# A change to a kernel

A Trainium2 kernel in raw Bass. Each change is traced through the code before it is run; then its result is given, and at the end why.

## The inputs

From the reference program:

~~~python
kernel_name = 'mk_prb_d1_jaxref_r8_709e4a'
_drawn_inputs = setup_inputs
def setup_inputs(seed: int=0):
    np.random.seed(seed)
    _w = jnp.asarray
    def _L0_attn_setup():
        import jax, jax.numpy as jnp
        import numpy as np
        B, S, D = (4, 256, 256)
        H, HD = (16, 128)
        key = jax.random.key(seed)
        ks = jax.random.split(key, 5)
        sd = 1.0 / np.sqrt(D)
        return {'hidden_states': jax.random.normal(ks[0], (B, S, D), dtype=jnp.float32), 'Wq': jax.random.uniform(ks[1], (D, H * HD), jnp.float32, -sd, sd), 'Wk': jax.random.uniform(ks[2], (D, H * HD), jnp.float32, -sd, sd), 'Wv': jax.random.uniform(ks[3], (D, H * HD), jnp.float32, -sd, sd), 'Wo': jax.random.uniform(ks[4], (H * HD, D), jnp.float32, -sd, sd)}
    _L0_attn_in = _L0_attn_setup()
    def _L0_ffn_setup():
        import jax, jax.numpy as jnp
        import numpy as np
        HID = 256
        INTER = 1024
        NEXP = 8
        TOPK = 2
        EPS = 1e-05
        def _mock_fused_moe(x, selected_experts, routing_weights, expert_weight):
            y = jnp.einsum('bsh,hd->bsd', x, expert_weight)
            scale = routing_weights.sum(axis=-1, keepdims=True)
            return y * scale
        key = jax.random.key(seed)
        ks = jax.random.split(key, 6)
        s = lambda fan_in: 1.0 / np.sqrt(fan_in)
        return {'hidden_states': jax.random.normal(ks[0], (4, 512, HID), dtype=jnp.float32), 'gate_w': jax.random.uniform(ks[1], (HID, NEXP), jnp.float32, -s(HID), s(HID)), 'up_w': jax.random.uniform(ks[2], (HID, INTER), jnp.float32, -s(HID), s(HID)), 'down_w': jax.random.uniform(ks[3], (INTER, HID), jnp.float32, -s(INTER), s(INTER)), 'expert_weight': jax.random.normal(ks[4], (HID, HID), dtype=jnp.float32), 'ln_gamma': jnp.ones((HID,), jnp.float32), 'ln_beta': jnp.zeros((HID,), jnp.float32)}
    _L0_ffn_in = _L0_ffn_setup()
    _d = {'L0_attn_hidden_states': _L0_attn_in['hidden_states'], 'L0_attn_Wq': _L0_attn_in['Wq'], 'L0_attn_Wk': _L0_attn_in['Wk'], 'L0_attn_Wv': _L0_attn_in['Wv'], 'L0_attn_Wo': _L0_attn_in['Wo'], 'L0_ffn_gate_w': _L0_ffn_in['gate_w'], 'L0_ffn_up_w': _L0_ffn_in['up_w'], 'L0_ffn_down_w': _L0_ffn_in['down_w'], 'L0_ffn_expert_weight': _L0_ffn_in['expert_weight'], 'L0_ffn_ln_gamma': _L0_ffn_in['ln_gamma'], 'L0_ffn_ln_beta': _L0_ffn_in['ln_beta']}
    _x0 = _d['L0_attn_hidden_states']
    _d['L0_attn_hidden_states'] = jax.random.normal(jax.random.fold_in(jax.random.key(seed), 1), (4, 1024, 256), dtype=_x0.dtype)
    del _x0
    return _d
def setup_inputs(seed=0):
    import zlib
    import numpy as np
    out = dict(_drawn_inputs(seed))
    spreads = {'L0_ffn_ln_gamma': (1.0, 0.2), 'L0_ffn_ln_beta': (0.0, 0.1)}
    factors = {}
    for name, (base, spread) in spreads.items():
        noise = np.random.default_rng([zlib.crc32(name.encode()), seed]).standard_normal(out[name].shape)
        drawn = base * np.exp(spread * noise) if base else spread * noise
        out[name] = jnp.asarray(drawn.astype(out[name].dtype))
    for name, factor in factors.items():
        out[name] = (out[name] * factor).astype(out[name].dtype)
    return out
~~~

## The kernel

This version passes the check below. Parts that the changes do not touch are left out, as marked.

~~~python
from contextlib import ExitStack
import concourse.bass as bass
from concourse import mybir
F32 = mybir.dt.float32
F32R = mybir.dt.float32r
BF16 = mybir.dt.bfloat16
I32 = mybir.dt.int32
ALU = mybir.AluOpType
ACT = mybir.ActivationFunctionType
AX = mybir.AxisListType
P = 128
EPS = 1e-5
MASKED = -1e30
RSQRT_GUESS = float(0x5F3759DF)
NEWTON = 3
TILES = 16
SLOTS = 24
UNITS = 12
HALVES = 4
WO_UNITS = 8
PARTS = 4
SLOT_BEGIN = [0, 4, 12, 16, 24]
PART_QK0, PART_QK1, PART_V, PART_O = range(4)
PROJ_BANK, SPARE0, SPARE1, TURN0, TURN1 = range(5)
SPARES = (SPARE0, SPARE1)
def step_order(last):
    scores = {0: [4, 5], 1: [6], 2: [7], 4: [8], 5: [9], 6: [10], 8: [11],
              12: [12, 13], 13: [14], 14: [15], 16: [16], 17: [17], 18: [18], 19: [19]}
    weights = {0: PART_QK0, 3: PART_O, 6: PART_QK1, 9: PART_V}
    units = {3: [("proj", 0, PROJ_BANK), ("proj", 1, SPARE0)], 4: [("proj", 2, SPARE1)],
             7: [("wo", 0, PROJ_BANK)], 9: [("wo", 1, SPARE0)], 10: [("proj", 3, SPARE1)],
             13: [("wo", 2, PROJ_BANK)], 14: [("proj", 4, PROJ_BANK)],
             15: [("proj", 5, SPARE0), ("wo", 3, PROJ_BANK)], 16: [("proj", 6, SPARE1)],
             18: [("wo", 4, PROJ_BANK)], 20: [("wo", 5, SPARE0)],
             21: [("proj", 7, SPARE1)], 22: [("proj", 8, PROJ_BANK)], 23: [("proj", 9, SPARE1)]}
    if last:
        norms = {s: [("stats", i, None)] for i, s in enumerate((5, 7, 8, 12))}
        norms |= {16: [("normed", 0, None)], 17: [("normed", 1, None)], 18: [("xturn", 0, SPARE1)], 19: [("xturn", 1, SPARE0)]}
        moved = {13: [], 14: [], 15: [("wo", 2, PROJ_BANK), ("wo", 3, SPARE0)]}
        units = {s: moved.get(s, units.get(s, [])) + norms.get(s, []) for s in range(SLOTS)}
    order = [("turn", 0, None)]
    for s in range(SLOTS):
        first, end = s in SLOT_BEGIN, s + 1 in SLOT_BEGIN
        now = [q for q in scores.get(s, []) if not (last and q >= TILES)]
        order += [("scores", q, None) for q in now]
        order += [u for u in units.get(s, []) if not (last and u[0] == "proj")]
        if first:
            order += [("exp", q, None) for q in now[:1]]
            order.append(("turn", s + 1, None))
# ... lines 50 to 55 left out
        order.append(("pv", s, None))
        if end:
            order.append(("out", SLOT_BEGIN.index(s + 1) - 1, None))
    if not last:
        return order + [("proj", 10, SPARE0), ("proj", 11, PROJ_BANK), ("wo", 6, SPARE1), ("wo", 7, TURN1)]
    return order + [("xturn", 2, SPARE1), ("xturn", 3, PROJ_BANK), ("wo", 6, SPARE0), ("wo", 7, TURN0)]
FIRST_ORDER = [("proj", 0), ("proj", 1), ("stats", 2), ("proj", 2), ("stats", 3), ("proj", 3),
               ("scores", 0), ("exp", 0), ("proj", 4), ("scores", 1), ("exp", 1), ("proj", 5),
               ("scores", 2), ("exp", 2), ("proj", 6), ("scores", 3), ("exp", 3), ("proj", 7),
               ("proj", 8), ("normed", 1), ("proj", 9), ("proj", 10), ("proj", 11)]
def layer_kernel(nc, x, wq, wk, wv, wo, gate_w, up_w, down_w, expert_w, gamma, beta, out):
    B, S, D = x.shape
    HEADS_D = wq.shape[1]
    INTER = up_w.shape[1]
    EXPERTS = gate_w.shape[1]
    KT = D // P
    NT = S // P
    CH = 512
    NC = S // CH
    TPC = CH // P
    IT = INTER // P
    PAIRS = HEADS_D // (2 * P)
    SCALE = float(P) ** -0.5
    GW = D + EXPERTS
    assert (D, S, KT, NT, NC, IT) == (256, 1024, 2, 8, 2, 8)
    x_v = x.rearrange("b (t p) d -> b p t d", p=P)
# ... lines 82 to 86 left out
    with ExitStack() as ctx:
        def sb(name, shape, dt=F32):
            return ctx.enter_context(nc.sbuf_tensor(name, shape, dt))
        def bank(name, n=1):
            return ctx.enter_context(nc.psum_tensor(name, [P, 512 * n], F32))
        def sem(name):
            return ctx.enter_context(nc.semaphore(name))
        xT_hi, xT_lo = (sb(f"xT_{h}", [P, KT, S], F32R) for h in ("hi", "lo"))
# ... lines 95 to 101 left out
        hid_hi = [shared[:, 8192 * c:8192 * c + 4096].rearrange("p (i s) -> p i s", i=IT) for c in range(NC)]
        hid_lo = [shared[:, 8192 * c + 4096:8192 * c + 8192].rearrange("p (i s) -> p i s", i=IT) for c in range(NC)]
        prob = [sb("prob0", [P, TPC, CH]), sb("prob1", [P, TPC, S])]
        xn = prob[0][:, :, :].rearrange("p r (a d) -> p (r a) d", a=2)
        hid = prob[1][:, :, :].rearrange("p r (a s) -> p (r a) s", a=2)
        pT_hi, pT_lo = (sb(f"pT_{h}", [P, 3, CH], F32R) for h in ("hi", "lo"))
        pD_hi, pD_lo = (sb(f"pD_{h}", [P, 2 * P], F32R) for h in ("hi", "lo"))
        w_raw = sb("w_raw", [P, PARTS, 512])
        w_hi, w_lo = (sb(f"w_{h}", [P, PARTS, 512], F32R) for h in ("hi", "lo"))
        up_hi, up_lo = (sb(f"up_{h}", [P, KT, INTER], F32R) for h in ("hi", "lo"))
        down_hi, down_lo = (sb(f"down_{h}", [P, IT, D], F32R) for h in ("hi", "lo"))
        eg_hi, eg_lo = (sb(f"eg_{h}", [P, KT, GW], F32R) for h in ("hi", "lo"))
        up_raw = prob[1][:, 0:2, :]
        down_raw = prob[1][:, 2:4, :].rearrange("p r (a n) -> p (r a) n", n=D)
        acc = sb("acc", [P, NT, D])
        eg_raw = acc[:, :, :].rearrange("p t d -> p (t d)")[:, 0:KT * GW].rearrange("p (k n) -> p k n", k=KT)
        xin = sb("xin", [P, NT, D])
        y = sb("y", [P, NT, D])
        gamma_b, beta_b = sb("gamma_b", [P, D]), sb("beta_b", [P, D])
        ident = sb("ident", [P, P])
        ident_bf, mask_bf = sb("ident_bf", [P, P], BF16), sb("mask_bf", [P, P], BF16)
        stats = sb("stats", [P, NT, 6])
        mean, var, rstd, tmp, half = (sb(n, [P, NT]) for n in ("mean", "var", "rstd", "tmp", "half"))
        halves, three_halves = sb("halves", [P, NT]), sb("three_halves", [P, NT])
        mean_x, rstd_x = sb("mean_x", [P, NT]), sb("rstd_x", [P, NT])
        top8 = sb("top8", [P, NT, 8])
        top2 = sb("top2", [P, NT])
# ... lines 129 to 131 left out
        ps_out, ps_proj = bank("ps_out"), bank("ps_proj")
        banks = [ps_scores[0][:, 0:512], ps_scores[0][:, 512:1024], ps_scores[1][:, 0:512],
                 ps_scores[1][:, 512:1024], ps_turn[0][:, :], ps_turn[1][:, :], ps_out[:, :], ps_proj[:, :]]
        unit_banks = [banks[7], banks[1], banks[3], banks[4], banks[5]]
        s_const = sem("constants_made")
        s_fraw = sem("ffn_weights_loaded")
        s_fhi, s_flo = sem("ffn_weights_hi"), sem("ffn_weights_lo")
        s_xin = sem("x_loaded")
        s_raw = [sem(f"weights_loaded{p}") for p in range(PARTS)]
        s_whi, s_wlo = ([sem(f"weights_{h}{p}") for p in range(PARTS)] for h in ("hi", "lo"))
        s_dve = sem("vector_chain")
        s_xn, s_xt, s_xthi, s_xtlo = sem("xn_made"), sem("xT_made"), sem("xT_hi_made"), sem("xT_lo_made")
        s_up, s_relu, s_hid, s_hhi, s_hlo = sem("up_done"), sem("relu_made"), sem("hid_made"), sem("hid_hi_made"), sem("hid_lo_made")
        s_dn, s_y, s_yn = sem("down_done"), sem("y_made"), sem("y_normed")
        s_stats, s_moments = sem("statistics_made"), sem("moments_made")
        s_pool, s_fin = sem("pool_chain"), sem("ffn_added")
        s_proj, s_projhi, s_projlo = sem("proj_done"), sem("proj_hi_made"), sem("proj_lo_made")
        s_sc, s_max, s_exp, s_rcp = (sem(n) for n in ("scores_done", "max_made", "exp_made", "rcp_made"))
        s_pt, s_pthi, s_ptlo, s_pv = sem("turned"), sem("pT_hi_made"), sem("pT_lo_made"), sem("pv_done")
        s_othi, s_otlo = sem("oT_hi_made"), sem("oT_lo_made")
        s_wo, s_acc, s_out = sem("wo_done"), sem("acc_added"), sem("acc_loaded_or_stored")
        MOMENTS = 4 + 4 * NEWTON
        CHAIN = 2 * NT
        POOL_CHAIN = 3 * MOMENTS + 2 * NT
        def tile_of(q):
            h = q // 4
            return h, h % 2, (h // 2) % 2, q % 4, 4 * (h % 2) + q % 4
# ... lines 159 to 169 left out
        def wo_tiles(i):
            t = 4 * (i // 2 % 2) + 2 * (i % 2)
            return t, t + 1
# ... lines 173 to 178 left out
        @block.sync
        def _(sp):
            sp.dma_start(xin[:, :, :], x_v[0]).then_inc(s_xin, 16)
            sp.dma_start(up_raw, up_w.rearrange("(k p) n -> p k n", p=P)).then_inc(s_fraw, 16)
            sp.dma_start(down_raw, down_w.rearrange("(k p) n -> p k n", p=P)).then_inc(s_fraw, 16)
            sp.dma_start(eg_raw[:, :, 0:D], expert_w.rearrange("(k p) n -> p k n", p=P)).then_inc(s_out, 16)
            with nc.allow_non_contiguous_dma(reason="rows of 8 gate weights"):
                sp.dma_start(eg_raw[:, :, D:GW], gate_w.rearrange("(k p) n -> p k n", p=P)).then_inc(s_out, 16)
            sp.dma_start(gamma_b[:, :], gamma.rearrange("(a d) -> a d", a=1).broadcast_to([P, D])).then_inc(s_fraw, 16)
            sp.dma_start(beta_b[:, :], beta.rearrange("(a d) -> a d", a=1).broadcast_to([P, D])).then_inc(s_fraw, 16)
            with sp.Fori(0, B) as b:
                with sp.Fori(0, PAIRS) as g:
                    n = b * PAIRS + g
                    for h, part in ((0, PART_QK0), (1, PART_QK1)):
                        raw = w_raw[:, part, :].rearrange("p (m k c) -> p m k c", m=2, k=KT)
                        sp.wait_ge(s_wlo[part], n + 1)
                        sp.dma_start(raw[:, 0], wq_v[g, h]).then_inc(s_raw[part], 16)
                        sp.dma_start(raw[:, 1], wk_v[g, h]).then_inc(s_raw[part], 16)
                    sp.wait_ge(s_wlo[PART_V], n + 1)
                    sp.dma_start(w_raw[:, PART_V, :].rearrange("p (k c) -> p k c", k=KT), wv_v[g]).then_inc(s_raw[PART_V], 16)
                    sp.wait_ge(s_wlo[PART_O], n + 1)
                    sp.dma_start(w_raw[:, PART_O, :].rearrange("p (s c) -> p s c", s=2), wo_v[g]).then_inc(s_raw[PART_O], 16)
                sp.wait_ge(s_fin, b * NT + NT)
                sp.dma_start(xin[:, :, :], x_v[(b + 1) % B]).then_inc(s_xin, 16)
        @block.gpsimd
        def _(pool):
            for part in range(PARTS):
# ... lines 206 to 217 left out
            def split_lo(n, part):
                pool.wait_ge(s_whi[part], n + 1)
                pool.tensor_tensor(w_lo[:, part, :], w_raw[:, part, :], w_hi[:, part, :], ALU.subtract).then_inc(s_wlo[part], 1)
            before, done = 3 + MOMENTS, [3]
            def link(b, ins):
                done[0] += 1
                ins.then_inc(s_pool, 1)
                pool.wait_ge(s_pool, done[0] if b is None else b * POOL_CHAIN + before + done[0])
            def moments(b, lo, k, mean, rstd):
                ts = slice(lo, lo + k)
                st = stats[:, ts, :]
                link(b, pool.tensor_tensor(tmp[:, ts], st[:, :, 1], st[:, :, 4], ALU.subtract))
# ... lines 230 to 244 left out
                        link(b, ins)
                ins.then_inc(s_moments, 1)
            pool.wait_ge(s_stats, 1)
            moments(None, 0, NT, mean_x, rstd_x)
            pool.wait_ge(s_fraw, 64)
            with pool.Fori(0, B) as b:
                for part in (PART_QK0, PART_QK1, PART_V):
                    split_lo(b * PAIRS, part)
                done[0] = 0
                for t in range(NT):
                    if t % TPC == 0:
                        pool.wait_ge(s_stats, b * 3 + 2 + t // TPC)
                        moments(b, t, TPC, mean, rstd)
                    pool.wait_ge(s_yn, b * NT + t + 1)
                    link(b, pool.tensor_tensor(y[:, t, :], y[:, t, :], gamma_b[:, :], ALU.mult))
                    link(b, pool.tensor_tensor(y[:, t, :], y[:, t, :], beta_b[:, :], ALU.add))
                    if t == 0:
                        pool.wait_ge(s_out, b * 16 + 32)
                        pool.wait_ge(s_flo, 3)
                    pool.tensor_tensor(acc[:, t, :], y[:, t, :], xin[:, t, :], ALU.add).then_inc(s_fin, 1)
                with pool.Fori(0, PAIRS - 1) as g:
                    n = b * PAIRS + g
                    split_lo(n + 1, PART_QK0)
                    split_lo(n, PART_O)
                    split_lo(n + 1, PART_QK1)
                    split_lo(n + 1, PART_V)
                split_lo(b * PAIRS + PAIRS - 1, PART_O)
                pool.wait_ge(s_stats, b * 3 + 4)
                moments(b, 0, NT, mean_x, rstd_x)
                assert done[0] == POOL_CHAIN
        @block.tensor
        def _(pe):
            def three(ps, w_parts, m_parts, first, final):
                for i, (a, c) in enumerate(((0, 1), (1, 0), (0, 0))):
                    mm = pe.matmul(ps, w_parts[a], m_parts[c], start=first and i == 0, stop=final and i == 2)
                return mm
            def xT(k, lo, n):
                return xT_hi[:, k, lo:lo + n], xT_lo[:, k, lo:lo + n]
# ... lines 283 to 305 left out
                pe.matmul(ps[:, qs], ident_bf[:, :], mask_bf[:, :], start=False, stop=True).then_inc(s_sc, 1)
            def step(b, n, last):
                free = {PROJ_BANK: (s_projlo, n * UNITS + UNITS), SPARE0: (s_projlo, n * UNITS + UNITS - 1), SPARE1: (s_acc, n * WO_UNITS + 1),
                        TURN0: (s_ptlo, n * SLOTS + SLOTS - 1), TURN1: (s_ptlo, n * SLOTS + SLOTS)}
                for kind, i, where in step_order(last):
                    if kind == "scores":
                        if i == 8:
# ... lines 313 to 364 left out
                        pe.wait_ge(*free[where])
                        x_transposed(unit_banks[where], b + 1, i)
                        free[where] = (s_xtlo, b * 4 + 4 + i + 1)
            def x_transposed(ps, b, g):
                pe.wait_ge(s_xn, b * NT + TPC * (g // 2 + 1))
                for r in range(TPC):
                    mm = pe.transpose(ps[:, r * P:(r + 1) * P], xn[:, TPC * (g // 2) + r, (g % 2) * P:(g % 2 + 1) * P], ident[:, :])
                mm.then_inc(s_xt, 1)
            pe.wait_ge(s_const, 2)
            for g in range(4):
                x_transposed(banks[4 + g], 0, g)
            with pe.Fori(0, B) as b:
                n0 = b * PAIRS
                pe.wait_ge(s_acc, n0 * WO_UNITS + 1)
                pe.wait_ge(s_flo, 1)
                for e in range(NC * IT):
                    c, i = e // IT, e % IT
                    if i == 0:
                        pe.wait_ge(s_xtlo, b * 4 + 2 * (c + 1))
                    if e >= 4:
                        pe.wait_ge(s_relu, b * 16 + e - 3)
                    for k in range(KT):
                        w = slice(i * P, (i + 1) * P)
                        mm = three(banks[e % 4], (up_hi[:, k, w], up_lo[:, k, w]), xT(k, c * CH, CH), k == 0, k == KT - 1)
                    mm.then_inc(s_up, 1)
                for t in range(NT):
                    c = t // TPC
                    toks = slice((t % TPC) * P, (t % TPC + 1) * P)
                    if t == 0:
                        pe.wait_ge(s_relu, b * 16 + 16)
                        pe.wait_ge(s_flo, 3)
                    if t >= 2:
                        pe.wait_ge(s_y, b * NT + t - 1)
                    for k in range(KT):
                        three(banks[2 + t % 2][:, 0:GW], xT(k, t * P, P), (eg_hi[:, k, :], eg_lo[:, k, :]), k == 0, k == KT - 1)
                    if t % TPC == 0:
                        pe.wait_ge(s_hlo, b * 16 + 8 * (c + 1))
                    for i in range(IT):
                        mm = three(banks[t % 2][:, 0:D], (hid_hi[c][:, i, toks], hid_lo[c][:, i, toks]),
                                   (down_hi[:, i, :], down_lo[:, i, :]), i == 0, i == IT - 1)
                    mm.then_inc(s_dn, 1)
                for kind, i in FIRST_ORDER:
# ... lines 407 to 423 left out
        def _(act):
            def hi(dst, src, scale=1.0):
                return act.activation(dst, src, ACT.Copy, scale=scale)
            def weights_hi(n, part):
                act.wait_ge(s_raw[part], n * (32 if part <= PART_QK1 else 16) + (32 if part <= PART_QK1 else 16))
                hi(w_hi[:, part, :], w_raw[:, part, :]).then_inc(s_whi[part], 1)
# ... lines 430 to 439 left out
            def step(b, n, last):
                for kind, i, where in step_order(last):
                    if kind == "exp":
                        exp(n, i)
                    elif kind == "turn":
                        dst, _, at = turned(i)
                        act.wait_ge(s_pt, n * SLOTS + i + 1)
                        hi(dst, ps_turn[i % 2][:, at:CH]).then_inc(s_pthi, 1)
                    elif kind == "out":
                        act.wait_ge(s_pv, n * SLOTS + SLOT_BEGIN[i + 1])
                        hi(oT_hi[:, i // 2, (i % 2) * CH:(i % 2 + 1) * CH], ps_out[:, :]).then_inc(s_othi, 1)
                    elif kind == "weights":
                        if i == PART_O:
                            act.wait_ge(s_acc, n * WO_UNITS + 1)
                        weights_hi(n if i == PART_O else n + 1, i)
                    elif kind == "proj":
                        proj_hi(unit_banks[where], n + 1, i)
                    elif kind == "xturn":
                        x_hi(unit_banks[where], b + 1, i)
            def x_hi(ps, b, g):
                act.wait_ge(s_xt, b * 4 + g + 1)
                hi(xT_hi[:, g % 2, (g // 2) * CH:(g // 2 + 1) * CH], ps).then_inc(s_xthi, 1)
            act.wait_ge(s_fraw, 64)
            act.wait_ge(s_out, 32)
            hi(up_hi[:, :, :], up_raw).then_inc(s_fhi, 1)
            hi(down_hi[:, :, :], down_raw).then_inc(s_fhi, 1)
            hi(eg_hi[:, :, :], eg_raw).then_inc(s_fhi, 1)
            for g in range(4):
                x_hi(banks[4 + g], 0, g)
            act.wait_ge(s_flo, 3)
            with act.Fori(0, B) as b:
                n0 = b * PAIRS
                for part in (PART_QK0, PART_QK1, PART_V):
                    weights_hi(n0, part)
                def hidden_hi(e):
                    act.wait_ge(s_hid, b * 16 + e + 1)
                    hi(hid_hi[e // IT][:, e % IT, :], hid[:, e % IT, :]).then_inc(s_hhi, 1)
# ... lines 477 to 480 left out
                    act.activation(hid[:, e % IT, :], banks[e % 4], ACT.Relu).then_inc(s_relu, 1)
                    if e > 0:
                        hidden_hi(e - 1)
                hidden_hi(NC * IT - 1)
                for kind, i in FIRST_ORDER:
                    if kind == "exp":
                        exp(n0, i)
# ... lines 488 to 496 left out
        def _(dve):
# ... lines 498 to 510 left out
            def step(b, n, last):
                for kind, i, where in step_order(last):
# ... lines 513 to 532 left out
                            last_add = dve.scalar_tensor_tensor(out=acc[:, t, :], in0=unit_banks[where][:, a * D:(a + 1) * D],
                                                                scalar=prob_rcp[:, q:q + 1], in1=acc[:, t, :], op0=ALU.mult, op1=ALU.add)
                        last_add.then_inc(s_acc, 1)
                    elif kind == "stats":
                        if i == 0:
                            dve.wait_ge(s_xin, b * 16 + 32)
                        ins = statistics(xin, 2 * i)
                        if i == NT // 2 - 1:
                            ins.then_inc(s_stats, 1)
                    elif kind == "normed":
                        if i == 0:
                            dve.wait_ge(s_moments, b * 3 + 4)
                        normed(i)
                    elif kind == "xturn":
                        x_lo(unit_banks[where], b + 1, i)
            dve.memset(ps_out[:, 0:1], 0.0).then_inc(s_otlo, 1)
            dve.memset(ps_proj[:, 0:1], 0.0).then_inc(s_acc, 1)
            dve.memset(pD_hi[:, 0:P].bitcast(F32), 0.0).then_inc(s_dve, 1)
            dve.memset(pD_lo[:, 0:P].bitcast(F32), 0.0).then_inc(s_dve, 1)
            before, done = 2, [2]
            def link(b, ins):
                done[0] += 1
                ins.then_inc(s_dve, 1)
                dve.wait_ge(s_dve, done[0] if b is None else b * CHAIN + before + done[0])
            def statistics(src, t):
                dve.bn_stats(stats[:, t, :], src[:, t, :])
                return dve.bn_stats(stats[:, t + 1, :], src[:, t + 1, :])
            def normed(half_of_tiles):
                for t in range(TPC * half_of_tiles, TPC * (half_of_tiles + 1)):
                    dve.tensor_scalar(xn[:, t, :], xin[:, t, :], mean_x[:, t:t + 1], rstd_x[:, t:t + 1],
                                      ALU.subtract, ALU.mult).then_inc(s_xn, 1)
            def x_lo(ps, b, g):
                dst = slice((g // 2) * CH, (g // 2 + 1) * CH)
                dve.wait_ge(s_xthi, b * 4 + g + 1)
                dve.tensor_tensor(xT_lo[:, g % 2, dst], ps, xT_hi[:, g % 2, dst], ALU.subtract).then_inc(s_xtlo, 1)
            dve.wait_ge(s_xin, 16)
            for i in range(NT // 2):
                last = statistics(xin, 2 * i)
            last.then_inc(s_stats, 1)
            for i, (raw, h_, l_) in enumerate(((up_raw, up_hi, up_lo), (down_raw, down_hi, down_lo), (eg_raw, eg_hi, eg_lo))):
                dve.wait_ge(s_fhi, i + 1)
                dve.tensor_tensor(l_[:, :, :], raw, h_[:, :, :], ALU.subtract).then_inc(s_flo, 1)
            dve.wait_ge(s_moments, 1)
            normed(0)
            normed(1)
            for g in range(4):
                x_lo(banks[4 + g], 0, g)
            with dve.Fori(0, B) as b:
                n0 = b * PAIRS
                done[0] = 0
                def feed_forward_sum(t):
                    dve.wait_ge(s_dn, b * NT + t + 1)
                    dve.tensor_copy(y[:, t, :], banks[t % 2][:, 0:D])
                    link(b, dve.max(top8[:, t, :], banks[2 + t % 2][:, D:GW]))
                    link(b, dve.tensor_tensor(top2[:, t:t + 1], top8[:, t, 0:1], top8[:, t, 1:2], ALU.add))
                    dve.scalar_tensor_tensor(out=y[:, t, :], in0=banks[2 + t % 2][:, 0:D], scalar=top2[:, t:t + 1], in1=y[:, t, :],
                                             op0=ALU.mult, op1=ALU.add).then_inc(s_y, 1)
                def normed_y(c):
                    dve.wait_ge(s_moments, b * 3 + 2 + c)
                    for t in range(TPC * c, TPC * (c + 1)):
                        dve.tensor_scalar(y[:, t, :], y[:, t, :], mean[:, t:t + 1], rstd[:, t:t + 1],
                                          ALU.subtract, ALU.mult).then_inc(s_yn, 1)
                def hidden_lo(e):
                    dve.wait_ge(s_hhi, b * 16 + e + 1)
                    dve.tensor_tensor(hid_lo[e // IT][:, e % IT, :], hid[:, e % IT, :], hid_hi[e // IT][:, e % IT, :],
                                      ALU.subtract).then_inc(s_hlo, 1)
# ... lines 599 to 602 left out
                    if e > 0:
                        hidden_lo(e - 1)
                hidden_lo(NC * IT - 1)
                for t in range(NT):
                    feed_forward_sum(t)
                    if t == TPC - 1 or t == NT - 1:
                        dve.wait_ge(s_y, b * NT + t + 1)
                    if t == TPC - 1:
                        statistics(y, 0)
                        statistics(y, 2).then_inc(s_stats, 1)
                    if t == 5:
                        normed_y(0)
                for kind, i in FIRST_ORDER:
                    if kind == "scores":
                        maximum(n0, i)
                    elif kind == "proj":
                        proj_lo(banks[4 + i % 4], n0, i)
                    elif kind == "stats":
                        ins = statistics(y, 2 * i)
                        if i == NT // 2 - 1:
                            ins.then_inc(s_stats, 1)
                    elif kind == "normed":
                        normed_y(i)
                with dve.Fori(0, PAIRS - 1) as g:
                    step(b, b * PAIRS + g, False)
                step(b, b * PAIRS + PAIRS - 1, True)
                assert done[0] == CHAIN
_INS = ["L0_attn_hidden_states", "L0_attn_Wq", "L0_attn_Wk", "L0_attn_Wv", "L0_attn_Wo", "L0_ffn_gate_w",
        "L0_ffn_up_w", "L0_ffn_down_w", "L0_ffn_expert_weight", "L0_ffn_ln_gamma", "L0_ffn_ln_beta"]
def kernel(**inputs):
# ... lines 633 to 638 left out
    for name in _INS:
        a = _np.ascontiguousarray(inputs[name])
        arrays[f"in_{name}_dram"] = a
        args.append(nc.dram_tensor(f"in_{name}_dram", a.shape, _mybir.dt.from_np(a.dtype), kind="ExternalInput").ap())
    shape = inputs[_INS[0]].shape
    out = nc.dram_tensor("out_0_dram", shape, _mybir.dt.float32, kind="ExternalOutput").ap()
# ... lines 645 to 648 left out
~~~

## The check

Each version is built for the chip and then run in the instruction-level simulator with its race detector on. The run must end, and the outputs must be finite and agree with the reference within bounds. A version can fail by a data race, a semaphore race, a deadlock, NaN or inf, wrong values, a read of memory that it has not written, or a refusal by the build. The simulator fills memory that was never written with NaN and refuses most reads of bytes that still belong to an earlier tile.

## Change 1, to the kernel above

~~~diff
--- before.py
+++ after.py
@@ -21,7 +21,7 @@
 PARTS = 4
 SLOT_BEGIN = [0, 4, 12, 16, 24]
 PART_QK0, PART_QK1, PART_V, PART_O = range(4)
-PROJ_BANK, SPARE0, SPARE1, TURN0, TURN1 = range(5)
+PROJ_BANK, SPARE0, SPARE1, TURN1 = range(4)
 SPARES = (SPARE0, SPARE1)
 def step_order(last):
     scores = {0: [4, 5], 1: [6], 2: [7], 4: [8], 5: [9], 6: [10], 8: [11],
@@ -34,16 +34,14 @@
              18: [("wo", 4, PROJ_BANK)], 20: [("wo", 5, SPARE0)],
              21: [("proj", 7, SPARE1)], 22: [("proj", 8, PROJ_BANK)], 23: [("proj", 9, SPARE1)]}
     if last:
-        norms = {s: [("stats", i, None)] for i, s in enumerate((5, 7, 8, 12))}
-        norms |= {16: [("normed", 0, None)], 17: [("normed", 1, None)], 18: [("xturn", 0, SPARE1)], 19: [("xturn", 1, SPARE0)]}
-        moved = {13: [], 14: [], 15: [("wo", 2, PROJ_BANK), ("wo", 3, SPARE0)]}
-        units = {s: moved.get(s, units.get(s, [])) + norms.get(s, []) for s in range(SLOTS)}
+        units = {s: [u if u[0] != "proj" else ("xturn", u[1], u[2]) if u[1] < 4 else ("expert", u[1] - 4, u[2])
+                     for u in some] for s, some in units.items()}
     order = [("turn", 0, None)]
     for s in range(SLOTS):
         first, end = s in SLOT_BEGIN, s + 1 in SLOT_BEGIN
         now = [q for q in scores.get(s, []) if not (last and q >= TILES)]
         order += [("scores", q, None) for q in now]
-        order += [u for u in units.get(s, []) if not (last and u[0] == "proj")]
+        order += units.get(s, [])
         if first:
             order += [("exp", q, None) for q in now[:1]]
             order.append(("turn", s + 1, None))
@@ -56,9 +54,11 @@
         order.append(("pv", s, None))
         if end:
             order.append(("out", SLOT_BEGIN.index(s + 1) - 1, None))
-    if not last:
-        return order + [("proj", 10, SPARE0), ("proj", 11, PROJ_BANK), ("wo", 6, SPARE1), ("wo", 7, TURN1)]
-    return order + [("xturn", 2, SPARE1), ("xturn", 3, PROJ_BANK), ("wo", 6, SPARE0), ("wo", 7, TURN0)]
+    if last:
+        order += [("expert", 6, SPARE0), ("expert", 7, PROJ_BANK)]
+    else:
+        order += [("proj", 10, SPARE0), ("proj", 11, PROJ_BANK)]
+    return order + [("wo", 6, SPARE1), ("wo", 7, TURN1)]
 FIRST_ORDER = [("proj", 0), ("proj", 1), ("stats", 2), ("proj", 2), ("stats", 3), ("proj", 3),
                ("scores", 0), ("exp", 0), ("proj", 4), ("scores", 1), ("exp", 1), ("proj", 5),
                ("scores", 2), ("exp", 2), ("proj", 6), ("scores", 3), ("exp", 3), ("proj", 7),
@@ -102,7 +102,6 @@
         hid_hi = [shared[:, 8192 * c:8192 * c + 4096].rearrange("p (i s) -> p i s", i=IT) for c in range(NC)]
         hid_lo = [shared[:, 8192 * c + 4096:8192 * c + 8192].rearrange("p (i s) -> p i s", i=IT) for c in range(NC)]
         prob = [sb("prob0", [P, TPC, CH]), sb("prob1", [P, TPC, S])]
-        xn = prob[0][:, :, :].rearrange("p r (a d) -> p (r a) d", a=2)
         hid = prob[1][:, :, :].rearrange("p r (a s) -> p (r a) s", a=2)
         pT_hi, pT_lo = (sb(f"pT_{h}", [P, 3, CH], F32R) for h in ("hi", "lo"))
         pD_hi, pD_lo = (sb(f"pD_{h}", [P, 2 * P], F32R) for h in ("hi", "lo"))
@@ -120,7 +119,7 @@
         gamma_b, beta_b = sb("gamma_b", [P, D]), sb("beta_b", [P, D])
         ident = sb("ident", [P, P])
         ident_bf, mask_bf = sb("ident_bf", [P, P], BF16), sb("mask_bf", [P, P], BF16)
-        stats = sb("stats", [P, NT, 6])
+        stats, stats_x = sb("stats", [P, NT, 6]), sb("stats_x", [P, NT, 6])
         mean, var, rstd, tmp, half = (sb(n, [P, NT]) for n in ("mean", "var", "rstd", "tmp", "half"))
         halves, three_halves = sb("halves", [P, NT]), sb("three_halves", [P, NT])
         mean_x, rstd_x = sb("mean_x", [P, NT]), sb("rstd_x", [P, NT])
@@ -132,9 +131,9 @@
         ps_out, ps_proj = bank("ps_out"), bank("ps_proj")
         banks = [ps_scores[0][:, 0:512], ps_scores[0][:, 512:1024], ps_scores[1][:, 0:512],
                  ps_scores[1][:, 512:1024], ps_turn[0][:, :], ps_turn[1][:, :], ps_out[:, :], ps_proj[:, :]]
-        unit_banks = [banks[7], banks[1], banks[3], banks[4], banks[5]]
+        unit_banks = [banks[7], banks[1], banks[3], banks[5]]
         s_const = sem("constants_made")
-        s_fraw = sem("ffn_weights_loaded")
+        s_upraw, s_downraw, s_gamma = sem("up_loaded"), sem("down_loaded"), sem("gamma_beta_loaded")
         s_fhi, s_flo = sem("ffn_weights_hi"), sem("ffn_weights_lo")
         s_xin = sem("x_loaded")
         s_raw = [sem(f"weights_loaded{p}") for p in range(PARTS)]
@@ -142,16 +141,17 @@
         s_dve = sem("vector_chain")
         s_xn, s_xt, s_xthi, s_xtlo = sem("xn_made"), sem("xT_made"), sem("xT_hi_made"), sem("xT_lo_made")
         s_up, s_relu, s_hid, s_hhi, s_hlo = sem("up_done"), sem("relu_made"), sem("hid_made"), sem("hid_hi_made"), sem("hid_lo_made")
-        s_dn, s_y, s_yn = sem("down_done"), sem("y_made"), sem("y_normed")
+        s_eg, s_egread = sem("expert_done"), sem("expert_read")
+        s_dn, s_top2, s_y, s_yn = sem("down_done"), sem("top2_made"), sem("y_made"), sem("y_normed")
         s_stats, s_moments = sem("statistics_made"), sem("moments_made")
         s_pool, s_fin = sem("pool_chain"), sem("ffn_added")
         s_proj, s_projhi, s_projlo = sem("proj_done"), sem("proj_hi_made"), sem("proj_lo_made")
         s_sc, s_max, s_exp, s_rcp = (sem(n) for n in ("scores_done", "max_made", "exp_made", "rcp_made"))
         s_pt, s_pthi, s_ptlo, s_pv = sem("turned"), sem("pT_hi_made"), sem("pT_lo_made"), sem("pv_done")
         s_othi, s_otlo = sem("oT_hi_made"), sem("oT_lo_made")
-        s_wo, s_acc, s_out = sem("wo_done"), sem("acc_added"), sem("acc_loaded_or_stored")
+        s_accx = sem("acc_is_x")
+        s_wo, s_acc, s_out = sem("wo_done"), sem("acc_added"), sem("expert_loaded_acc_stored")
         MOMENTS = 4 + 4 * NEWTON
-        CHAIN = 2 * NT
         POOL_CHAIN = 3 * MOMENTS + 2 * NT
         def tile_of(q):
             h = q // 4
@@ -179,13 +179,15 @@
         @block.sync
         def _(sp):
             sp.dma_start(xin[:, :, :], x_v[0]).then_inc(s_xin, 16)
-            sp.dma_start(up_raw, up_w.rearrange("(k p) n -> p k n", p=P)).then_inc(s_fraw, 16)
-            sp.dma_start(down_raw, down_w.rearrange("(k p) n -> p k n", p=P)).then_inc(s_fraw, 16)
             sp.dma_start(eg_raw[:, :, 0:D], expert_w.rearrange("(k p) n -> p k n", p=P)).then_inc(s_out, 16)
             with nc.allow_non_contiguous_dma(reason="rows of 8 gate weights"):
                 sp.dma_start(eg_raw[:, :, D:GW], gate_w.rearrange("(k p) n -> p k n", p=P)).then_inc(s_out, 16)
-            sp.dma_start(gamma_b[:, :], gamma.rearrange("(a d) -> a d", a=1).broadcast_to([P, D])).then_inc(s_fraw, 16)
-            sp.dma_start(beta_b[:, :], beta.rearrange("(a d) -> a d", a=1).broadcast_to([P, D])).then_inc(s_fraw, 16)
+            sp.dma_start(up_raw, up_w.rearrange("(k p) n -> p k n", p=P)).then_inc(s_upraw, 16)
+            sp.dma_start(down_raw, down_w.rearrange("(k p) n -> p k n", p=P)).then_inc(s_downraw, 16)
+            sp.dma_start(gamma_b[:, :], gamma.rearrange("(a d) -> a d", a=1).broadcast_to([P, D])).then_inc(s_gamma, 16)
+            sp.dma_start(beta_b[:, :], beta.rearrange("(a d) -> a d", a=1).broadcast_to([P, D])).then_inc(s_gamma, 16)
+            sp.wait_ge(s_xt, 4)
+            sp.dma_start(xin[:, :, :], x_v[1 % B]).then_inc(s_xin, 16)
             with sp.Fori(0, B) as b:
                 with sp.Fori(0, PAIRS) as g:
                     n = b * PAIRS + g
@@ -198,8 +200,9 @@
                     sp.dma_start(w_raw[:, PART_V, :].rearrange("p (k c) -> p k c", k=KT), wv_v[g]).then_inc(s_raw[PART_V], 16)
                     sp.wait_ge(s_wlo[PART_O], n + 1)
                     sp.dma_start(w_raw[:, PART_O, :].rearrange("p (s c) -> p s c", s=2), wo_v[g]).then_inc(s_raw[PART_O], 16)
-                sp.wait_ge(s_fin, b * NT + NT)
-                sp.dma_start(xin[:, :, :], x_v[(b + 1) % B]).then_inc(s_xin, 16)
+                sp.wait_ge(s_xt, b * 4 + 8)
+                sp.dma_start(xin[:, :, :], x_v[(b + 2) % B]).then_inc(s_xin, 16)
+            sp.wait_ge(s_xin, 16 * B + 32)
         @block.gpsimd
         def _(pool):
             for part in range(PARTS):
@@ -223,7 +226,7 @@
                 done[0] += 1
                 ins.then_inc(s_pool, 1)
                 pool.wait_ge(s_pool, done[0] if b is None else b * POOL_CHAIN + before + done[0])
-            def moments(b, lo, k, mean, rstd):
+            def moments(b, stats, lo, k, mean, rstd):
                 ts = slice(lo, lo + k)
                 st = stats[:, ts, :]
                 link(b, pool.tensor_tensor(tmp[:, ts], st[:, :, 1], st[:, :, 4], ALU.subtract))
@@ -245,23 +248,30 @@
                         link(b, ins)
                 ins.then_inc(s_moments, 1)
             pool.wait_ge(s_stats, 1)
-            moments(None, 0, NT, mean_x, rstd_x)
-            pool.wait_ge(s_fraw, 64)
+            moments(None, stats_x, 0, NT, mean_x, rstd_x)
+            pool.wait_ge(s_gamma, 32)
+            pool.wait_ge(s_flo, 1)
             with pool.Fori(0, B) as b:
                 for part in (PART_QK0, PART_QK1, PART_V):
                     split_lo(b * PAIRS, part)
                 done[0] = 0
+                pool.wait_ge(s_out, b * 16 + 32)
+                pool.dma_start(acc[:, :, :], x_v[b]).then_inc(s_accx, 16)
+                done[0] = 0
+                pool.wait_ge(s_stats, b * 3 + 2)
+                moments(b, stats_x, 0, NT, mean_x, rstd_x)
                 for t in range(NT):
                     if t % TPC == 0:
-                        pool.wait_ge(s_stats, b * 3 + 2 + t // TPC)
-                        moments(b, t, TPC, mean, rstd)
+                        pool.wait_ge(s_moments, b * 3 + 2 + t // TPC)
+                        pool.wait_ge(s_stats, b * 3 + 3 + t // TPC)
+                        moments(b, stats, t, TPC, mean, rstd)
                     pool.wait_ge(s_yn, b * NT + t + 1)
                     link(b, pool.tensor_tensor(y[:, t, :], y[:, t, :], gamma_b[:, :], ALU.mult))
                     link(b, pool.tensor_tensor(y[:, t, :], y[:, t, :], beta_b[:, :], ALU.add))
                     if t == 0:
-                        pool.wait_ge(s_out, b * 16 + 32)
-                        pool.wait_ge(s_flo, 3)
-                    pool.tensor_tensor(acc[:, t, :], y[:, t, :], xin[:, t, :], ALU.add).then_inc(s_fin, 1)
+                        pool.wait_ge(s_accx, b * 16 + 16)
+                    pool.tensor_tensor(acc[:, t, :], y[:, t, :], acc[:, t, :], ALU.add).then_inc(s_fin, 1)
+                assert done[0] == POOL_CHAIN
                 with pool.Fori(0, PAIRS - 1) as g:
                     n = b * PAIRS + g
                     split_lo(n + 1, PART_QK0)
@@ -269,9 +279,6 @@
                     split_lo(n + 1, PART_QK1)
                     split_lo(n + 1, PART_V)
                 split_lo(b * PAIRS + PAIRS - 1, PART_O)
-                pool.wait_ge(s_stats, b * 3 + 4)
-                moments(b, 0, NT, mean_x, rstd_x)
-                assert done[0] == POOL_CHAIN
         @block.tensor
         def _(pe):
             def three(ps, w_parts, m_parts, first, final):
@@ -306,7 +313,7 @@
                 pe.matmul(ps[:, qs], ident_bf[:, :], mask_bf[:, :], start=False, stop=True).then_inc(s_sc, 1)
             def step(b, n, last):
                 free = {PROJ_BANK: (s_projlo, n * UNITS + UNITS), SPARE0: (s_projlo, n * UNITS + UNITS - 1), SPARE1: (s_acc, n * WO_UNITS + 1),
-                        TURN0: (s_ptlo, n * SLOTS + SLOTS - 1), TURN1: (s_ptlo, n * SLOTS + SLOTS)}
+                        TURN1: (s_ptlo, n * SLOTS + SLOTS)}
                 for kind, i, where in step_order(last):
                     if kind == "scores":
                         if i == 8:
@@ -365,42 +372,57 @@
                         pe.wait_ge(*free[where])
                         x_transposed(unit_banks[where], b + 1, i)
                         free[where] = (s_xtlo, b * 4 + 4 + i + 1)
+                    elif kind == "expert":
+                        pe.wait_ge(*free[where])
+                        expert_products(unit_banks[where], b + 1, i)
+                        free[where] = (s_egread, b * NT + NT + i + 1)
             def x_transposed(ps, b, g):
                 pe.wait_ge(s_xn, b * NT + TPC * (g // 2 + 1))
                 for r in range(TPC):
-                    mm = pe.transpose(ps[:, r * P:(r + 1) * P], xn[:, TPC * (g // 2) + r, (g % 2) * P:(g % 2 + 1) * P], ident[:, :])
+                    mm = pe.transpose(ps[:, r * P:(r + 1) * P], xin[:, TPC * (g // 2) + r, (g % 2) * P:(g % 2 + 1) * P], ident[:, :])
                 mm.then_inc(s_xt, 1)
+            def expert_products(ps, b, t):
+                pe.wait_ge(s_xtlo, b * 4 + 2 * (t // TPC) + 2)
+                for k in range(KT):
+                    mm = three(ps[:, 0:GW], xT(k, t * P, P), (eg_hi[:, k, :], eg_lo[:, k, :]), k == 0, k == KT - 1)
+                mm.then_inc(s_eg, 1)
             pe.wait_ge(s_const, 2)
             for g in range(4):
                 x_transposed(banks[4 + g], 0, g)
+            pe.wait_ge(s_flo, 1)
+            for t in range(NT):
+                if t >= 4:
+                    pe.wait_ge(s_egread, t - 3)
+                expert_products(banks[t % 4], 0, t)
             with pe.Fori(0, B) as b:
                 n0 = b * PAIRS
-                pe.wait_ge(s_acc, n0 * WO_UNITS + 1)
-                pe.wait_ge(s_flo, 1)
+                pe.wait_ge(s_flo, 2)
                 for e in range(NC * IT):
                     c, i = e // IT, e % IT
-                    if i == 0:
-                        pe.wait_ge(s_xtlo, b * 4 + 2 * (c + 1))
+                    if e == 0:
+                        pe.wait_ge(s_egread, b * NT + 5)
+                    if e == 1:
+                        pe.wait_ge(s_egread, b * NT + NT)
+                    if e == 3:
+                        pe.wait_ge(s_acc, n0 * WO_UNITS + 1)
                     if e >= 4:
                         pe.wait_ge(s_relu, b * 16 + e - 3)
                     for k in range(KT):
                         w = slice(i * P, (i + 1) * P)
                         mm = three(banks[e % 4], (up_hi[:, k, w], up_lo[:, k, w]), xT(k, c * CH, CH), k == 0, k == KT - 1)
                     mm.then_inc(s_up, 1)
+                pe.wait_ge(s_flo, 3)
                 for t in range(NT):
                     c = t // TPC
                     toks = slice((t % TPC) * P, (t % TPC + 1) * P)
-                    if t == 0:
-                        pe.wait_ge(s_relu, b * 16 + 16)
-                        pe.wait_ge(s_flo, 3)
-                    if t >= 2:
-                        pe.wait_ge(s_y, b * NT + t - 1)
-                    for k in range(KT):
-                        three(banks[2 + t % 2][:, 0:GW], xT(k, t * P, P), (eg_hi[:, k, :], eg_lo[:, k, :]), k == 0, k == KT - 1)
+                    if t < 4:
+                        pe.wait_ge(s_relu, b * 16 + 13 + t)
+                    else:
+                        pe.wait_ge(s_y, b * NT + t - 3)
                     if t % TPC == 0:
                         pe.wait_ge(s_hlo, b * 16 + 8 * (c + 1))
                     for i in range(IT):
-                        mm = three(banks[t % 2][:, 0:D], (hid_hi[c][:, i, toks], hid_lo[c][:, i, toks]),
+                        mm = three(banks[t % 4][:, 0:D], (hid_hi[c][:, i, toks], hid_lo[c][:, i, toks]),
                                    (down_hi[:, i, :], down_lo[:, i, :]), i == 0, i == IT - 1)
                     mm.then_inc(s_dn, 1)
                 for kind, i in FIRST_ORDER:
@@ -459,18 +481,17 @@
             def x_hi(ps, b, g):
                 act.wait_ge(s_xt, b * 4 + g + 1)
                 hi(xT_hi[:, g % 2, (g // 2) * CH:(g // 2 + 1) * CH], ps).then_inc(s_xthi, 1)
-            act.wait_ge(s_fraw, 64)
             act.wait_ge(s_out, 32)
+            hi(eg_hi[:, :, :], eg_raw).then_inc(s_fhi, 1)
+            act.wait_ge(s_upraw, 16)
             hi(up_hi[:, :, :], up_raw).then_inc(s_fhi, 1)
-            hi(down_hi[:, :, :], down_raw).then_inc(s_fhi, 1)
-            hi(eg_hi[:, :, :], eg_raw).then_inc(s_fhi, 1)
             for g in range(4):
                 x_hi(banks[4 + g], 0, g)
+            act.wait_ge(s_downraw, 16)
+            hi(down_hi[:, :, :], down_raw).then_inc(s_fhi, 1)
             act.wait_ge(s_flo, 3)
             with act.Fori(0, B) as b:
                 n0 = b * PAIRS
-                for part in (PART_QK0, PART_QK1, PART_V):
-                    weights_hi(n0, part)
                 def hidden_hi(e):
                     act.wait_ge(s_hid, b * 16 + e + 1)
                     hi(hid_hi[e // IT][:, e % IT, :], hid[:, e % IT, :]).then_inc(s_hhi, 1)
@@ -481,6 +502,8 @@
                     act.activation(hid[:, e % IT, :], banks[e % 4], ACT.Relu).then_inc(s_relu, 1)
                     if e > 0:
                         hidden_hi(e - 1)
+                    if e >= NC * IT - 3:
+                        weights_hi(n0, (PART_QK0, PART_QK1, PART_V)[e - NC * IT + 3])
                 hidden_hi(NC * IT - 1)
                 for kind, i in FIRST_ORDER:
                     if kind == "exp":
@@ -533,62 +556,56 @@
                             last_add = dve.scalar_tensor_tensor(out=acc[:, t, :], in0=unit_banks[where][:, a * D:(a + 1) * D],
                                                                 scalar=prob_rcp[:, q:q + 1], in1=acc[:, t, :], op0=ALU.mult, op1=ALU.add)
                         last_add.then_inc(s_acc, 1)
-                    elif kind == "stats":
+                    elif kind == "expert":
                         if i == 0:
-                            dve.wait_ge(s_xin, b * 16 + 32)
-                        ins = statistics(xin, 2 * i)
-                        if i == NT // 2 - 1:
-                            ins.then_inc(s_stats, 1)
-                    elif kind == "normed":
-                        if i == 0:
-                            dve.wait_ge(s_moments, b * 3 + 4)
-                        normed(i)
+                            dve.wait_ge(s_fin, b * NT + NT)
+                        expert_read(unit_banks[where], b + 1, i)
                     elif kind == "xturn":
                         x_lo(unit_banks[where], b + 1, i)
             dve.memset(ps_out[:, 0:1], 0.0).then_inc(s_otlo, 1)
             dve.memset(ps_proj[:, 0:1], 0.0).then_inc(s_acc, 1)
             dve.memset(pD_hi[:, 0:P].bitcast(F32), 0.0).then_inc(s_dve, 1)
             dve.memset(pD_lo[:, 0:P].bitcast(F32), 0.0).then_inc(s_dve, 1)
-            before, done = 2, [2]
-            def link(b, ins):
-                done[0] += 1
-                ins.then_inc(s_dve, 1)
-                dve.wait_ge(s_dve, done[0] if b is None else b * CHAIN + before + done[0])
-            def statistics(src, t):
+            def statistics(stats, src, t):
                 dve.bn_stats(stats[:, t, :], src[:, t, :])
                 return dve.bn_stats(stats[:, t + 1, :], src[:, t + 1, :])
             def normed(half_of_tiles):
                 for t in range(TPC * half_of_tiles, TPC * (half_of_tiles + 1)):
-                    dve.tensor_scalar(xn[:, t, :], xin[:, t, :], mean_x[:, t:t + 1], rstd_x[:, t:t + 1],
+                    dve.tensor_scalar(xin[:, t, :], xin[:, t, :], mean_x[:, t:t + 1], rstd_x[:, t:t + 1],
                                       ALU.subtract, ALU.mult).then_inc(s_xn, 1)
             def x_lo(ps, b, g):
                 dst = slice((g // 2) * CH, (g // 2 + 1) * CH)
                 dve.wait_ge(s_xthi, b * 4 + g + 1)
                 dve.tensor_tensor(xT_lo[:, g % 2, dst], ps, xT_hi[:, g % 2, dst], ALU.subtract).then_inc(s_xtlo, 1)
+            def expert_read(ps, b, t):
+                dve.wait_ge(s_eg, b * NT + t + 1)
+                dve.tensor_copy(y[:, t, :], ps[:, 0:D])
+                dve.max(top8[:, t, :], ps[:, D:GW]).then_inc(s_egread, 1)
             dve.wait_ge(s_xin, 16)
             for i in range(NT // 2):
-                last = statistics(xin, 2 * i)
+                last = statistics(stats_x, xin, 2 * i)
             last.then_inc(s_stats, 1)
-            for i, (raw, h_, l_) in enumerate(((up_raw, up_hi, up_lo), (down_raw, down_hi, down_lo), (eg_raw, eg_hi, eg_lo))):
+            def ffn_weights_lo(i, raw, h_, l_):
                 dve.wait_ge(s_fhi, i + 1)
                 dve.tensor_tensor(l_[:, :, :], raw, h_[:, :, :], ALU.subtract).then_inc(s_flo, 1)
+            ffn_weights_lo(0, eg_raw, eg_hi, eg_lo)
+            ffn_weights_lo(1, up_raw, up_hi, up_lo)
             dve.wait_ge(s_moments, 1)
             normed(0)
             normed(1)
             for g in range(4):
                 x_lo(banks[4 + g], 0, g)
+            for t in range(NT):
+                expert_read(banks[t % 4], 0, t)
+            ffn_weights_lo(2, down_raw, down_hi, down_lo)
             with dve.Fori(0, B) as b:
                 n0 = b * PAIRS
-                done[0] = 0
                 def feed_forward_sum(t):
                     dve.wait_ge(s_dn, b * NT + t + 1)
-                    dve.tensor_copy(y[:, t, :], banks[t % 2][:, 0:D])
-                    link(b, dve.max(top8[:, t, :], banks[2 + t % 2][:, D:GW]))
-                    link(b, dve.tensor_tensor(top2[:, t:t + 1], top8[:, t, 0:1], top8[:, t, 1:2], ALU.add))
-                    dve.scalar_tensor_tensor(out=y[:, t, :], in0=banks[2 + t % 2][:, 0:D], scalar=top2[:, t:t + 1], in1=y[:, t, :],
+                    dve.scalar_tensor_tensor(out=y[:, t, :], in0=y[:, t, :], scalar=top2[:, t:t + 1], in1=banks[t % 4][:, 0:D],
                                              op0=ALU.mult, op1=ALU.add).then_inc(s_y, 1)
                 def normed_y(c):
-                    dve.wait_ge(s_moments, b * 3 + 2 + c)
+                    dve.wait_ge(s_moments, b * 3 + 3 + c)
                     for t in range(TPC * c, TPC * (c + 1)):
                         dve.tensor_scalar(y[:, t, :], y[:, t, :], mean[:, t:t + 1], rstd[:, t:t + 1],
                                           ALU.subtract, ALU.mult).then_inc(s_yn, 1)
@@ -603,14 +620,26 @@
                     if e > 0:
                         hidden_lo(e - 1)
                 hidden_lo(NC * IT - 1)
+                dve.wait_ge(s_egread, b * NT + NT)
+                dve.tensor_tensor(top2[:, :], top8[:, :, 0], top8[:, :, 1], ALU.add).then_inc(s_top2, 1)
+                dve.wait_ge(s_top2, b + 1)
+                dve.wait_ge(s_xin, b * 16 + 32)
                 for t in range(NT):
                     feed_forward_sum(t)
+                    if t < NT // 2:
+                        last = statistics(stats_x, xin, 2 * t)
+                        if t == NT // 2 - 1:
+                            last.then_inc(s_stats, 1)
                     if t == TPC - 1 or t == NT - 1:
                         dve.wait_ge(s_y, b * NT + t + 1)
                     if t == TPC - 1:
-                        statistics(y, 0)
-                        statistics(y, 2).then_inc(s_stats, 1)
+                        statistics(stats, y, 0)
+                        statistics(stats, y, 2).then_inc(s_stats, 1)
                     if t == 5:
+                        dve.wait_ge(s_moments, b * 3 + 2)
+                        normed(0)
+                        normed(1)
+                    if t == 6:
                         normed_y(0)
                 for kind, i in FIRST_ORDER:
                     if kind == "scores":
@@ -618,7 +647,7 @@
                     elif kind == "proj":
                         proj_lo(banks[4 + i % 4], n0, i)
                     elif kind == "stats":
-                        ins = statistics(y, 2 * i)
+                        ins = statistics(stats, y, 2 * i)
                         if i == NT // 2 - 1:
                             ins.then_inc(s_stats, 1)
                     elif kind == "normed":
@@ -626,7 +655,6 @@
                 with dve.Fori(0, PAIRS - 1) as g:
                     step(b, b * PAIRS + g, False)
                 step(b, b * PAIRS + PAIRS - 1, True)
-                assert done[0] == CHAIN
 _INS = ["L0_attn_hidden_states", "L0_attn_Wq", "L0_attn_Wk", "L0_attn_Wv", "L0_attn_Wo", "L0_ffn_gate_w",
         "L0_ffn_up_w", "L0_ffn_down_w", "L0_ffn_expert_weight", "L0_ffn_ln_gamma", "L0_ffn_ln_beta"]
 def kernel(**inputs):
~~~

### Trace

1. Hunks in order.
- Constants: `TURN0` goes; `unit_banks` becomes banks 7, 1, 3, 5.
- `step_order(last)`: proj 0..3 become `xturn`, proj 4..9 become `expert` 0..5; the tail is expert 6, 7, wo 6 (SPARE1), wo 7 (TURN1).
- `xn` goes; `stats_x` is new; `s_fraw` splits into `s_upraw`, `s_downraw`, `s_gamma`; new `s_eg`, `s_egread`, `s_top2`, `s_accx`.
- SP: loads reordered; `xin` reloads wait on `s_xt`; final `s_xin` wait.
- Pool: `moments` takes `stats`; a DMA of `x_v[b]` into `acc`; x moments move to the loop head; new `s_moments` waits.
- PE: `expert_products`; transposes read `xin`; up and down waits change; down uses `banks[t % 4]`.
- ACT: order eg, up, down; `weights_hi` moves into the relu loop.
- DVE: `expert_read`; `normed` in place; `top2` in one instruction; x statistics move into the sum loop; the `s_dve` links go.

2. Prologue. `s_fhi` and `s_flo` count eg=1, up=2, down=3 on both ACT and DVE. PE waits 1 before the expert products, 2 before up, 3 before down. The chain stats → moments (`s_moments` 1) → `normed` (`s_xn` 8) → transposes (`s_xt` 4) → `x_hi` → `x_lo` → experts has no cycle. `s_out` 32 is the full count of both eg loads; `s_gamma` 32 likewise.

3. `xin`. Can a reload overtake a reader? The second load waits `s_xt` 4; the fourth transpose group waited `s_xn` 8, so all of `normed` finished. In the loop `s_xt >= b*4+8`: 8 at b=0, 20 at b=3, total 4+16=20. DVE waits `s_xin >= b*16+32`: 32 at b=0, 80 at b=3; total 32+64=96=`16*B+32`. `normed` follows `s_moments >= b*3+2`, which follows the statistics through `s_stats >= b*3+2`. `s_xn` after batch b is 8+8(b+1), matching `(b+1)*NT+8`. Consecutive `s_xin` increments are ordered through DVE's wait, `s_xn` and `s_xt`. Closed by `sp.wait_ge(s_xt, b * 4 + 8)`.

4. `s_stats` per batch: x statistics (b*3+2), tiles 0-3 (b*3+3), tiles 4-7 (b*3+4). Pool's waits match. `s_moments`: x b*3+2, y b*3+3 and b*3+4, matching `normed_y`. Inside the t loop the shared `tmp` is guarded by the new `s_moments` wait. At the loop head no such wait is printed, but Pool earlier waited `s_yn`, which follows `s_moments >= b*3+4`. For b=0, Pool's `split_lo` waits `s_whi`, behind relu 13, behind the experts and `normed`, behind `s_moments` 1. Three `moments` calls and 16 links give `POOL_CHAIN`.

5. Moved `weights_hi`: a cycle? ACT issues it at e=13..15, waiting `s_raw`, which SP fills after `s_wlo >= n+1`. At b=1, n=8: Pool's inner loop ends at `split_lo(7, ...)`; with the priming increment implied by SP's first wait, `s_wlo` is 9. SP must first pass `s_xt >= 8`, met in the previous last step. Pool's three splits precede the x moments, which DVE needs only at t==5, after all relus. No cycle forms.

6. DMA into `acc`. `eg_raw` aliases `acc`; its readers are covered by `pool.wait_ge(s_flo, 1)`, which follows `s_fhi` 1. For later batches `s_out >= b*16+32` covers the store, whose lines are left out. The add waits `s_accx >= b*16+16`: 16, 32, 48, 64. Same dtype, SBUF destination, legal on the GpSimd queue. The residual is raw x, as before.

7. Last-step banks on PE. Units: slot 3 xturn 0 (bank 7), xturn 1 (bank 1); slot 4 xturn 2 (bank 3); slot 10 xturn 3 (bank 3); slot 14 expert 0 (7), 15 expert 1 (1), 16 expert 2 (3), 21 expert 3 (3), 22 expert 4 (7), 23 expert 5 (3), then 6 (1), 7 (7). Each waits `free[where]` and sets it; expert i at b=0 gives `s_egread` 9+i, the count after 8 prologue reads. `s_egread` rides on `max`, the second DVE reader of the bank; the copy precedes it in the strict FIFO queue. Expert 0 waits `s_xtlo >= (b+1)*4+2`, expert 4 waits `+4`; xturn 3 came at slot 10. ACT has no `expert` branch and needs none. Does the early xturn overwrite `xT` under a reader? Batch b's last projections belong to step n-1; their PE matmuls complete in program order before the transposes whose `s_xt` releases `x_hi`. How scores use banks 1 and 3, and the `wo` branch, are left out; each unit stands at the slot and bank of its non-last counterpart.

8. Up matmuls. e=0 writes bank 0 after `s_egread >= b*8+5`; in the prologue t=4 is bank 0's last expert (count 5). e=1 waits all 8, which covers banks 1, 2, 3 in the prologue and expert 6 in bank 1 later. e=3 waits `s_acc >= n0*8+1`: 65 at b=1, covering wo 6 in bank 3. The removed waits were `s_xtlo` and the early `s_acc`. `s_xtlo` is implied, since PE waited `b*4+4` in expert 4. Banks 0 and 2 at b≥1 last held scores 12..15 of the last step; their readers (maximum, exp) precede turns and `pv` that PE already issued; the wait lines are left out. At b≥1, `hid` and `hid_hi` guards sit in left-out lines that the diff leaves alone; their earlier users precede expert 4's read or PE's up matmuls.

9. Does `hid_hi` (in `shared`) clash with wo 6, 7 once the `s_acc` wait moved to e=3? Those matmuls complete before up 0, in PE program order, and `s_up` releases the relu. Closed on the PE side; the layout of `shared` is left out.

10. Down matmuls. Bank t<4 was last read by relu e=12+t, count 13+t: matches. t≥4 waits `s_y >= b*8+t-3`, the sum of tile t-4. FIRST_ORDER projections use banks 4..7; wo 7 in bank 5 is covered by the e=3 wait, bank 7 by e=1. Scores there reuse banks 0..3 after sums 4..7, where the passing code had sums in all four banks too; the PE wait is left out, so this stays a residual risk. At PE's t=7 only `s_y` 4 is known, against 6 before.

11. `y`, `top8`, `top2`. `expert_read` i=0 waits `s_fin >= b*8+8`, so Pool finished with `y`. That follows `s_y`, `s_top2`, so `top8` is free too. `top2` waits `s_egread >= b*8+8`, then `s_top2`. `feed_forward_sum` reads `y` written by copies that carry no increment; the `max` behind each copy does, and DVE waited for all eight. The Trainium skill (VectorE: DVE Perf Modes) states a semaphore or one intervening DVE op removes the stale read. `top2` rewrite at b+1 follows `s_y` 8. The formula is `y*top2 + down`, equal to the old one. One PSUM input, fp32 pointer scalar in SBUF.

12. `stats_x` rewrite at b+1 follows DVE's wait on `s_moments >= b*3+2`; `mean_x` rewrite follows `s_stats`, after `normed` and several DVE waits. Growth is 192 bytes for `stats_x` and six semaphores net.

13. Weighing. All counts agree at b=0, middle and b=3, and no printed line shows a fault. The riskiest new access is Pool's DMA into `acc`, closed by `pool.wait_ge(s_flo, 1)` and `pool.wait_ge(s_out, b * 16 + 32)`. Remaining risk lies in bank waits that are left out (steps 8, 10). The version is expected to pass.

Verdict before the run: it passes the check (chance of passing: 66 in 100).

### Result

The version passed the check.

## Why change 1 passed

A near version failed with a semaphore race:

~~~text
SemaphoreRace: The program ends on core 0 but no engine of the core is ordered after these semaphore increments. Wait for each on core 0 before the program ends (a plain Pool drain also waits for Pool's own DMAs):
  semaphore $106 x_loaded: SP (I-114) (incremented it to 96)
~~~

From that version to this one:

~~~diff
--- before.py
+++ after.py
@@ -203,4 +203,5 @@
                 sp.wait_ge(s_xt, b * 4 + 8)
                 sp.dma_start(xin[:, :, :], x_v[(b + 2) % B]).then_inc(s_xin, 16)
+            sp.wait_ge(s_xin, 16 * B + 32)
         @block.gpsimd
         def _(pool):
~~~

The change makes SP load `xin` one batch further ahead (`x_v[(b + 2) % B]` in place of `x_v[(b + 1) % B]`), and the weak place is the last load. `s_xin` gets two prologue loads (16, 32) and one per trip of `sp.dma_start(xin[:, :, :], x_v[(b + 2) % B])`: 48, 64, 80, 96. DVE's loop wait `dve.wait_ge(s_xin, b * 16 + 32)` takes the values 32, 48, 64, 80, so the load of trip b=3, which raises the count to 96, has no consumer.

`sp.wait_ge(s_xin, 16 * B + 32)` waits for exactly 96. Without it the near version got the message "no engine of the core is ordered after these semaphore increments", naming `x_loaded`, SP, I-114 and the value 96. That rule, a wait for each increment that the message lists before the program ends, comes from the message; an unawaited last DMA was not run on the chip.

The kernel before the change had no such line and needed none: one prologue load and four loop loads gave 80, and the `stats` branch of the last step waited `b * 16 + 32`, which is 80 at b=3.

The reloads themselves stay behind their readers through `sp.wait_ge(s_xt, 4)` and `sp.wait_ge(s_xt, b * 4 + 8)`, which reaches 20 at b=3, the total of all transposes.

The trace in hindsight. Step 3 decided it: DVE's waits end at 80, the total is 96, equal to `16*B+32`. It did not say what the line prevents, and step 13 named the DMA into `acc` as the riskiest access.

Step 11 holds in "That follows `s_y`, `s_top2`" but leaves the chain out: `s_fin` follows `s_yn`, which follows `s_moments`, `s_stats` and `s_y`, and DVE passes its own `dve.wait_ge(s_top2, b + 1)` before the first sum, so `top8` is free.

Steps 5 (the priming increment of `s_wlo`), 6 (the store), 7, 8, 9 and 10 rested on left-out lines. The pass settles the bank doubts of steps 8 and 10 for the simulator only.

To carry over. When a change moves a prefetch DMA further ahead in a loop, count the semaphore's final value against the highest wait on it. The load of the last trip may have lost its consumer and then needs a wait before the program ends (a plain Pool drain also waits for Pool's own DMAs).
